# A change to a kernel

A Trainium2 kernel in Tile. Each change is traced through the code before it is run; then its result is given, and at the end why.

## The inputs

From the reference program:

~~~python
kernel_name = 'mk_seq_postln_d2_jaxref_r8_8b5587'
~~~

The reference program's inputs, by name, type and shape:

~~~text
L0_attn_x: float32 [16, 256, 128]
L0_attn_Wq: float32 [128, 128]
L0_attn_Wk: float32 [128, 128]
L0_attn_Wv: float32 [128, 128]
L0_attn_Eq: float32 [129, 8]
L0_attn_Ek: float32 [129, 8]
L0_attn_Ev: float32 [129, 8]
L0_ffn_Wqkv: float32 [6, 128, 3072]
L0_ffn_q_scale: float32 [6, 64]
L0_ffn_k_scale: float32 [6, 64]
L0_ffn_Wo: float32 [6, 1024, 128]
L0_ffn_ln_g: float32 [6, 128]
L0_ffn_ln_b: float32 [6, 128]
L0_ffn_W1: float32 [6, 128, 682]
L0_ffn_b1: float32 [6, 682]
L0_ffn_W2: float32 [6, 341, 128]
L0_ffn_b2: float32 [6, 128]
L1_attn_Wqkv: float32 [128, 384]
L1_attn_bqkv: float32 [384]
L1_attn_Wout: float32 [128, 128]
L1_attn_bout: float32 [128]
L1_ffn_gate_w: float32 [128, 8]
L1_ffn_w1: float32 [8, 128, 64]
L1_ffn_b1: float32 [8, 64]
L1_ffn_w2: float32 [8, 64, 128]
L1_ffn_b2: float32 [8, 128]
~~~

## The kernel

This version passes the check below. Parts that the changes do not touch are left out, as marked.

~~~python
import math
from contextlib import ExitStack
from types import SimpleNamespace
import numpy as np
import concourse.bass as bass
import concourse.tile as tile
from concourse import mybir
from concourse.masks import make_identity
from concourse._compat import with_exitstack
F32 = mybir.dt.float32
AF = mybir.ActivationFunctionType
ALU = mybir.AluOpType
AX = mybir.AxisListType
PSUM = bass.MemoryType.PSUM
DRAM = bass.MemoryType.DRAM
P = 128
NB, S, D = 16, 256, 128
NT = S // P
H, HD = 16, 8
MAXD = 64
NREL = 2 * MAXD + 1
NEXT = 2 * S - 1
NTAB = 2 * S - 16
DEPTH = 6
DH = 64
INNER = H * DH
DI = 341
WIN = 32
QK_SCALE = 8.0
NE, EC = 8, 64
LN_EPS = 1e-5
NEG = -1e30
ENGINES = (
# ... lines 34 to 38 left out
def shape_constants():
# ... lines 40 to 55 left out
    c["seld"] = np.tile(np.eye(HD, dtype=f), (16, 1))
# ... lines 57 to 88 left out
    c["lower"] = np.ascontiguousarray(np.tile(low.reshape(1, -1), (P, 1)))
    return {k: np.ascontiguousarray(v, dtype=f) for k, v in c.items()}
def bcast(ap, shape):
    return ap.to_broadcast(list(shape))
@with_exitstack
def transformer_kernel(ctx: ExitStack, tc: tile.TileContext, I, out: bass.AP):
    nc = tc.nc
    V, A, G, T = nc.vector, nc.scalar, nc.gpsimd, nc.tensor
    const = ctx.enter_context(tc.tile_pool(name="const", bufs=1))
    xp = ctx.enter_context(tc.tile_pool(name="xp", bufs=1))
    lnp = ctx.enter_context(tc.tile_pool(name="lnp", bufs=4))
    wp = ctx.enter_context(tc.tile_pool(name="wp", bufs=2))
    wq = ctx.enter_context(tc.tile_pool(name="wq", bufs=1))
    p2 = ctx.enter_context(tc.tile_pool(name="p2", bufs=2, space=PSUM))
    p1 = ctx.enter_context(tc.tile_pool(name="p1", bufs=4, space=PSUM))
    def big():
        return p2.tile([P, 1024], F32, name="big")
    def small():
        return p1.tile([P, 512], F32, name="small")
    flip = [0]
    def evac(o, i):
        flip[0] += 1
        if flip[0] % 3:
            A.copy(o, i)
        else:
            V.tensor_copy(o, i)
    ident = const.tile([P, P], F32, name="ident")
    make_identity(nc, ident)
    mhalf = const.tile([P, 1], F32, name="mhalf")
    V.memset(mhalf, -0.5)
    xb = [xp.tile([P, NT, D], F32, name=f"xb{b}") for b in range(NB)]
    def inv_sqrt(o, i):
        G.tensor_tensor(o, i, bcast(mhalf, i.shape), ALU.pow)
    def layernorm(o, i):
        st = lnp.tile([P, 6], F32, name="ln_st")
        V.bn_stats(st, i)
        mv = lnp.tile([P, 2], F32, name="ln_mv")
        V.bn_aggr(mv, st)
        ve = lnp.tile([P, 1], F32, name="ln_ve")
        V.tensor_scalar_add(ve, mv[:, 1:2], LN_EPS)
        rs = lnp.tile([P, 1], F32, name="ln_rs")
        inv_sqrt(rs, ve)
        V.tensor_scalar(o, i, mv[:, 0:1], rs, ALU.subtract, ALU.mult)
    def load_weights(i, what):
        if what in "qkv":
            at = "qkv".index(what) * INNER
            t = wq.tile([P, INNER], F32, name=f"w_{what}")
            nc.sync.dma_start(t, I["L0_ffn_Wqkv"][i, :, at : at + INNER])
        elif what == "o":
            t = wq.tile([P, INNER // P, D], F32, name="w_o")
            nc.sync.dma_start(t, I["L0_ffn_Wo"][i].rearrange("(c p) f -> p c f", p=P))
        elif what == "w1":
            t = wp.tile([P, 2 * DI], F32, name="w_1")
            nc.sync.dma_start(t, I["L0_ffn_W1"][i])
        else:
            t = wp.tile([P, 3, D], F32, name="w_2")
# ... lines 145 to 149 left out
    def load_layer(i):
        return {what: load_weights(i, what) for what in ("q", "k", "v", "o", "w1", "w2")}
    def in_order(first):
        last = {}
        for ins in list(nc.cur_bb.bb.instructions)[first:]:
            if ins.engine not in ENGINES:
                continue
            if ins.engine in last:
                tc.add_manual_dep(
# ... lines 159 to 166 left out
    env = SimpleNamespace(
        big=big,
        small=small,
        evac=evac,
        ident=ident,
        inv_sqrt=inv_sqrt,
        layernorm=layernorm,
# ... lines 174 to 178 left out
    with tc.tile_pool(name="xap", bufs=1) as xap:
        xa = [xap.tile([P, NT, D], F32, name=f"xa{b}") for b in range(NB)]
# ... lines 181 to 183 left out
def relative_attention(tc, I, xb, env):
    nc = tc.nc
    V, A, G, T = nc.vector, nc.scalar, nc.gpsimd, nc.tensor
    big, small, evac, ident = env.big, env.small, env.evac, env.ident
    layernorm = env.layernorm
    scale = 1.0 / HD**0.5
    with ExitStack() as ctx:
        tab = ctx.enter_context(tc.tile_pool(name="r_tab", bufs=1))
        xin = ctx.enter_context(tc.tile_pool(name="r_xin", bufs=2))
        def load_x(b):
            t = xin.tile([P, NT, D], F32, name="r_x")
            nc.sync.dma_start(t, I["L0_attn_x"][b].rearrange("(t p) f -> p t f", p=P))
            return t
        x_next = load_x(0)
        wv = tab.tile([P, D], F32, name="r_wv")
        nc.sync.dma_start(wv, I["L0_attn_Wv"])
        dmask = tab.tile([P, 16], F32, name="r_dmask")
        nc.sync.dma_start(dmask, I["dmask"])
        seld = tab.tile([P, HD], F32, name="r_seld")
        nc.sync.dma_start(seld, I["seld"])
        wrep, wpad = {}, {}
        tq = tab.tile([P, NTAB], F32, name="r_tq")
        tk = tab.tile([P, NTAB], F32, name="r_tk")
        pp = tab.tile([P, NT, S], F32, name="r_pp")
        tv = tab.tile([P, 384, HD], F32, name="r_tv")
        with tc.tile_pool(name="r_setup", bufs=1) as su, tc.tile_pool(
            name="r_dram", bufs=1, space=DRAM
        ) as dr:
            for n, src in (("q", "L0_attn_Wq"), ("k", "L0_attn_Wk")):
                w = su.tile([P, D], F32, name=f"r_w{n}")
                nc.sync.dma_start(w, I[src])
                wrep[n] = tab.tile([P, H, 16, HD], F32, name=f"r_wrep{n}")
                V.tensor_copy(
                    wrep[n],
                    bcast(w.rearrange("p (h d) -> p h d", h=H).unsqueeze(2), (P, H, 16, HD)),
                )
                wpad[n] = tab.tile([P, 4, 4, 32], F32, name=f"r_wpad{n}")
# ... lines 221 to 225 left out
            for n in ("Eq", "Ek"):
                lo = su.tile([P, HD], F32, name=f"r_{n}lo")
                hi = su.tile([1, HD], F32, name=f"r_{n}hi")
# ... lines 229 to 231 left out
            for n in ("c_asc", "c_desc"):
                lo = su.tile([P, NEXT], F32, name=f"r_{n}lo")
                hi = su.tile([1, NEXT], F32, name=f"r_{n}hi")
# ... lines 235 to 237 left out
            sel = su.tile([HD, 16, P], F32, name="r_sel")
            nc.sync.dma_start(sel, I["sel"].rearrange("d (g m) -> d g m", g=16))
            sumsel = su.tile([P, 8, P], F32, name="r_sumsel")
            nc.sync.dma_start(sumsel, I["sumsel"].rearrange("p (g m) -> p g m", g=8))
            tkq = su.tile([P, NTAB], F32, name="r_tkq")
            def toeplitz(dst, n, c):
                ps = small()
                T.matmul(ps[0:HD, 0:NEXT], lhsT=em[n][0], rhs=cc[c][0], start=True, stop=False)
                T.matmul(ps[0:HD, 0:NEXT], lhsT=em[n][1], rhs=cc[c][1], start=False, stop=True)
                ext = su.tile([HD, NEXT], F32, name=f"r_ext{n}{c}")
                V.tensor_copy(ext, ps[0:HD, 0:NEXT])
# ... lines 249 to 261 left out
            prod = su.tile([P, NTAB], F32, name="r_prod")
# ... lines 263 to 275 left out
            anti = su.tile([P, P], F32, name="r_anti")
            nc.sync.dma_start(anti, I["anti"])
            ev = I["L0_attn_Ev"]
            evx = dr.tile([NEXT, HD], F32, name="r_evx")
            first = S - 1 - MAXD
            last = NEXT - first - NREL
            nc.sync.dma_start(evx[0:first], bcast(ev[0:1], (first, HD)))
            nc.sync.dma_start(evx[first : first + NREL], ev)
            nc.sync.dma_start(evx[first + NREL : NEXT], bcast(ev[NREL - 1 : NREL], (last, HD)))
            win = su.tile([P, 384 * HD], F32, name="r_win")
            nc.sync.dma_start(
# ... lines 287 to 295 left out
        one = ctx.enter_context(tc.tile_pool(name="r_one", bufs=1))
        two = ctx.enter_context(tc.tile_pool(name="r_two", bufs=2))
        layer0 = None
        for b in range(NB):
# ... lines 300 to 305 left out
            for t in range(NT):
                T.transpose(ps[:, t * P : (t + 1) * P], x[:, t, :], ident)
            xT = two.tile([P, S], F32, name="r_xT")
            V.tensor_copy(xT, ps[:, 0:S])
            qk = {}
            for n in ("q", "k"):
# ... lines 312 to 320 left out
                qk[n] = one.tile([P, 4, S], F32, name=f"r_{n}P")
# ... lines 322 to 331 left out
            v = one.tile([P, NT, D], F32, name="r_v")
            A.copy(v.rearrange("p t f -> p (t f)"), ps[:, 0 : NT * D])
            kd = one.tile([P, H, S], F32, name="r_kd")
            for h0 in range(0, H, 4):
# ... lines 336 to 344 left out
                V.tensor_mul(
                    kd[:, h0 : h0 + 4, :].rearrange("p h (g j) -> p (h g) j", j=16),
                    ps.rearrange("p (a j) -> p a j", j=16),
                    bcast(dmask.unsqueeze(1), (P, 64, 16)),
                )
            for lc in range(NT):
                L = slice(lc * P, (lc + 1) * P)
                qd = one.tile([P, H, P], F32, name="r_qd")
                for h0 in range(0, H, 8):
# ... lines 354 to 362 left out
                    V.tensor_mul(
                        qd[:, h0 : h0 + 8, :].rearrange("p h (g j) -> p (h g) j", j=16),
                        ps.rearrange("p (a j) -> p a j", j=16),
                        bcast(dmask.unsqueeze(1), (P, 64, 16)),
                    )
                rk = one.tile([P, NT, H, P], F32, name="r_rk")
                for mc in range(NT):
                    for g0 in range(0, 8, 4):
# ... lines 371 to 382 left out
                        V.tensor_add(
# ... lines 384 to 386 left out
                            ps,
                            bcast(
                                pp[:, mc, ls : ls + 64]
                                .rearrange("p (g j) -> p g j", j=16)
                                .unsqueeze(2),
                                (P, 4, H, 16),
                            ),
                        )
                rq = one.tile([P, H, S], F32, name="r_rq")
# ... lines 396 to 410 left out
                pT = one.tile([P, NT, H, P], F32, name="r_pT")
                den = two.tile([P, H], F32, name="r_den")
                def logits(a):
# ... lines 414 to 423 left out
                    lg = two.tile([P, 4, S], F32, name="r_lg")
                    V.tensor_add(lg, ps, rq[:, hs, :])
                    ps = big().rearrange("p (g s) -> p g s", g=4)
                    for g in range(4):
                        for mc in range(NT):
                            T.transpose(
                                ps[:, g, mc * P : (mc + 1) * P], rk[:, mc, 4 * a + g, :], ident
                            )
                    V.tensor_add(lg, ps, lg)
                    mx = two.tile([P, 4], F32, name="r_mx")
                    V.tensor_reduce(mx, lg, AX.X, ALU.max, negate=True)
                    nb = two.tile([P, 4], F32, name="r_nb")
                    V.tensor_scalar_mul(nb, mx, scale)
                    pr = two.tile([P, 4, S], F32, name="r_pr")
                    for g in range(4):
                        A.activation(
                            pr[:, g, :],
                            lg[:, g, :],
                            AF.Exp,
                            bias=nb[:, g : g + 1],
                            scale=scale,
                            accum_out=den[:, 4 * a + g : 4 * a + g + 1],
                        )
                    return pr
                prs = {}
                for a in range(5):
                    if a < 4:
                        prs[a] = logits(a)
                    if a:
                        for mc in range(NT):
                            ps = small().rearrange("p (g s) -> p g s", g=4)
                            for g in range(4):
                                T.transpose(
                                    ps[:, g, :], prs[a - 1][:, g, mc * P : (mc + 1) * P], ident
                                )
                            A.copy(pT[:, mc, 4 * a - 4 : 4 * a, :], ps)
                z = one.tile([P, H, P], F32, name="r_z")
                for g0 in range(0, 8, 4):
# ... lines 462 to 468 left out
                                rhs=pT[:, mc, :, 16 * (g0 + g) : 16 * (g0 + g + 1)],
                                start=(mc == 0),
                                stop=(mc == NT - 1),
                            )
                    V.tensor_mul(
                        z[:, :, 16 * g0 : 16 * g0 + 64].rearrange("p h (g j) -> p g h j", j=16),
                        ps,
                        bcast(dmask.unsqueeze(1).unsqueeze(1), (P, 4, H, 16)),
                    )
                ps = small()
                for h in range(H):
                    o = ps[:, h * HD : (h + 1) * HD]
                    for mc in range(NT):
                        T.matmul(
                            o,
                            lhsT=pT[:, mc, h, :],
                            rhs=v[:, mc, h * HD : (h + 1) * HD],
                            start=(mc == 0),
                            stop=False,
                        )
                    T.matmul(o, lhsT=z[:, h, :], rhs=seld, start=False, stop=True)
                rd = two.tile([P, H], F32, name="r_rd")
                V.reciprocal(rd, den)
                y = two.tile([P, H, HD], F32, name="r_y")
                V.tensor_mul(
                    y,
                    ps[:, 0:D].rearrange("p (h d) -> p h d", h=H),
                    bcast(rd.unsqueeze(2), (P, H, HD)),
                )
                yf = y.rearrange("p h d -> p (h d)")
                V.tensor_add(yf, yf, x[:, lc, :])
                layernorm(xb[b][:, lc, :], yf)
        return layer0
def local_layers(tc, I, xa, xb, layer0, env):
    nc = tc.nc
    V, A, G, T = nc.vector, nc.scalar, nc.gpsimd, nc.tensor
    big, small, evac, ident = env.big, env.small, env.evac, env.ident
    HF = DH // 2
    NP = H // 2
    with ExitStack() as octx:
        cst = octx.enter_context(tc.tile_pool(name="w_cst", bufs=1))
        rot = cst.tile([P, 4, NT, DH], F32, name="w_rot")
        nc.sync.dma_start(rot, I["rot"].rearrange("p (a t d) -> p a t d", a=4, t=NT))
        band = [cst.tile([P, 2 * WIN], F32, name=f"w_band{t}") for t in range(NT)]
        for t in range(NT):
            nc.sync.dma_start(band[t], I[f"band{t}"])
        V.tensor_scalar_mul(rot[:, 0:2], rot[:, 0:2], QK_SCALE)
        sc = {}
        for n in ("q", "k"):
            sc[n] = cst.tile([P, DEPTH, DH], F32, name=f"w_{n}s")
            nc.sync.dma_start(
                sc[n].rearrange("p i d -> p (i d)"),
                I[f"L0_ffn_{n}_scale"].rearrange("i d -> (i d)").partition_broadcast(P),
            )
        b2 = cst.tile([P, DEPTH, D], F32, name="w_b2")
        nc.sync.dma_start(
            b2.rearrange("p i d -> p (i d)"),
            I["L0_ffn_b2"].rearrange("i d -> (i d)").partition_broadcast(P),
        )
        lng = cst.tile([P, DEPTH], F32, name="w_lng")
        lnb = cst.tile([P, DEPTH], F32, name="w_lnb")
        b1 = cst.tile([P, DEPTH, 2, 3], F32, name="w_b1")
        with nc.allow_non_contiguous_dma(reason="small vectors, one element per partition"):
            nc.sync.dma_start(lng, I["L0_ffn_ln_g"].rearrange("i p -> p i"))
            nc.sync.dma_start(lnb, I["L0_ffn_ln_b"].rearrange("i p -> p i"))
            for s in range(2):
                for c in range(3):
                    n = min(P, DI - c * P)
                    o = s * DI + c * P
                    nc.sync.dma_start(
                        b1[0:n, :, s, c], I["L0_ffn_b1"][:, o : o + n].rearrange("i p -> p i")
                    )
        one = octx.enter_context(tc.tile_pool(name="a_one", bufs=1))
        two = octx.enter_context(tc.tile_pool(name="a_two", bufs=2))
        thr = octx.enter_context(tc.tile_pool(name="a_thr", bufs=3))
        fou = octx.enter_context(tc.tile_pool(name="a_fou", bufs=4))
        NTL = NB * NT
        N = DEPTH * NTL
        weights = [layer0] + [dict() for _ in range(DEPTH - 1)]
        tabs = [None] * DEPTH
        st = [dict() for _ in range(N)]
        xin, xs_of, kT_of, ffn = {}, {}, {}, {}
        def where(m):
            i, n = divmod(m, NTL)
            return i, n // NT, n % NT
        def source(i, b):
            return (xb if i == 0 else xa)[b]
        def both_tables():
            A.add_instruction(
                mybir.InstLoadActFuncSet(
                    name=nc.get_next_instruction_name(),
                    engine=mybir.EngineType.Activation,
                    ins=[],
                    outs=[],
                    act_func_set_id=6,
                )
            )
        def power(v, y):
            A.activation(y, v, AF.Ln)
            A.activation(y, y, AF.Exp, scale=-0.5)
            G.tensor_mul(v, v, y)
            G.tensor_mul(v, v, y)
            G.tensor_scalar(v, v, -0.5, 1.5, ALU.mult, ALU.add)
            G.tensor_mul(y, v, y)
        def shifted(src, pool, name):
            xt = pool.tile([P, NT, D], F32, name=name)
            hf = D // 2
            nc.sync.dma_start(xt[:, :, 0:hf], src[:, :, 0:hf])
            nc.sync.dma_start(xt[1:P, :, hf:D], src[0 : P - 1, :, hf:D])
            nc.sync.dma_start(xt[0:1, 1, hf:D], src[P - 1 : P, 0, hf:D])
            G.memset(xt[0:1, 0, hf:D], 0.0)
            return xt
        def tables(i):
            tabs[i] = {}
            for n, at in (("q", 0), ("k", 2)):
                s_ = sc[n][:, i, :]
                ta = two.tile([P, NT, DH], F32, name=f"a_ta{n}")
                tb = two.tile([P, NT, DH], F32, name=f"a_tb{n}")
                G.tensor_mul(ta, rot[:, at], bcast(s_.unsqueeze(1), (P, NT, DH)))
                for lo, hi in ((0, HF), (HF, 0)):
                    G.tensor_mul(
                        tb[:, :, lo : lo + HF],
                        rot[:, at + 1, :, lo : lo + HF],
                        bcast(s_[:, hi : hi + HF].unsqueeze(1), (P, NT, HF)),
                    )
                tabs[i][n] = (ta, tb)
        def fetch(m):
            i, b, t = where(m)
            if t == 0:
                xin[m] = shifted(source(i, b), two, "a_xt")
        def inputs(m):
            i, b, t = where(m)
            if t == 0:
                if b == 0:
                    tables(i)
                xt = xin.pop(m)
                xs = thr.tile([P, NT, P + DH], F32, name="a_xs")
                ps = small()
                for k in range(NT):
                    T.transpose(ps[:, k * P : (k + 1) * P], xt[:, k, :], ident)
                A.copy(xs[:, :, 0:P], ps[:, 0:S].rearrange("p (t s) -> p t s", t=NT))
                G.tensor_copy(xs[:, :, P : P + DH], xs[:, :, 0:DH])
                xs_of[i, b] = xs
        def ahead(m, what):
            i, n = divmod(m, NTL)
            if n == NTL - 1 and i + 1 < DEPTH:
                for x in what:
                    weights[i + 1][x] = env.load_weights(i + 1, x)
        def project(m, j):
            i, b, t = where(m)
            ta, tb = tabs[i]["qk"[j]]
            ps = big()
            for c in range(2):
                T.matmul(
                    ps[:, c * 512 : (c + 1) * 512],
                    lhsT=xs_of[i, b][:, t, 0:P],
                    rhs=weights[i]["qk"[j]][:, c * 512 : (c + 1) * 512],
                    start=True,
                    stop=True,
                )
            ps3 = ps.rearrange("p (h d) -> p h d", h=H)
            u = two.tile([P, H, DH], F32, name=f"a_u{j}")
            r = one.tile([P, H, DH], F32, name=f"a_r{j}")
            sq = one.tile([P, H, DH], F32, name=f"a_sq{j}")
            A.activation(sq, ps3, AF.Square)
            V.tensor_mul(u, ps3, bcast(ta[:, t].unsqueeze(1), (P, H, DH)))
            swapped = bass.AP(
                ps.tensor, ps.offset + HF, [list(ps.ap[0]), [DH, H], [-HF, 2], [1, HF]]
            )
            V.tensor_mul(
                r.rearrange("p h (s e) -> p h s e", s=2),
                swapped,
                bcast(tb[:, t].rearrange("p (s e) -> p s e", s=2).unsqueeze(1), (P, H, 2, HF)),
            )
            G.tensor_add(u, u, r)
            st[m]["u", j], st[m]["sq", j] = u, sq
            ahead(m, "qk"[j])
        def lengths(m):
            ss = two.tile([P, 2, H], F32, name="a_ss")
            for j in range(2):
                V.tensor_reduce(ss[:, j], st[m]["sq", j], AX.X, ALU.add)
            st[m]["ss"] = ss
        def normalise(m):
            ss = st[m]["ss"]
            G.tensor_scalar_max(ss, ss, 1e-24)
            y = two.tile([P, 2, H], F32, name="a_y")
            power(ss, y)
            for j in range(2):
                u = st[m]["u", j]
                G.tensor_mul(u, u, bcast(y[:, j].unsqueeze(2), (P, H, DH)))
        def project_v(m):
            i, b, t = where(m)
            xs = xs_of[i, b]
            va = thr.tile([P, 2, NP, DH], F32, name="a_va")
            vb = thr.tile([P, 2, NP, DH], F32, name="a_vb")
            wv = weights[i]["v"].rearrange("p (c e d) -> p c e d", c=NP, e=2)
            for e in range(2):
                ps = small()
                T.matmul(
                    ps,
                    lhsT=xs[:, t, DH * e : DH * e + P],
                    rhs=wv[:, :, e, :],
                    start=True,
                    stop=True,
                )
                A.copy(va[:, e].rearrange("p c d -> p (c d)"), ps)
            if t == 0:
                G.memset(vb[0:WIN, 0], 0.0)
                G.memset(vb[DH : DH + WIN, 1], 0.0)
            else:
                before = st[m - 1]["va"]
                nc.sync.dma_start(vb[0:WIN, 0], before[P - WIN : P, 0])
                nc.sync.dma_start(vb[DH : DH + WIN, 1], before[WIN:DH, 1])
            nc.sync.dma_start(vb[WIN:P, 0], va[0 : P - WIN, 0])
            nc.sync.dma_start(vb[0:WIN, 1], va[P - WIN : P, 1])
            nc.sync.dma_start(vb[WIN:DH, 1], va[0:WIN, 1])
            nc.sync.dma_start(vb[DH + WIN : P, 1], va[DH : DH + WIN, 1])
            st[m]["va"], st[m]["vb"] = va, vb
            ahead(m, "v")
        def turn(m, j):
            i, b, t = where(m)
            if j == 0:
                dst = two.tile([P, NP, P], F32, name="a_qT")
                st[m]["qT"] = dst
            else:
                if t == 0:
                    kT_of[i, b] = two.tile([P, NP, WIN + S], F32, name="a_kT")
                    G.memset(kT_of[i, b][:, :, 0:WIN], 0.0)
                dst = kT_of[i, b][:, :, WIN + t * P : WIN + (t + 1) * P]
            u = st[m]["u", j].rearrange("p h d -> p (h d)")
            for c in range(2):
                ps = small().rearrange("p (c s) -> p c s", c=4)
                for k in range(4):
                    o = (4 * c + k) * P
                    T.transpose(ps[:, k, :], u[:, o : o + P], ident)
                if j == 1 and c == 1:
                    V.tensor_copy(dst[:, 4 * c : 4 * c + 4], ps)
                else:
                    A.copy(dst[:, 4 * c : 4 * c + 4], ps)
        def logits(m):
            i, b, t = where(m)
            qT, kT = st[m]["qT"], kT_of[i, b]
            ps = big().rearrange("p (s c k) -> p s c k", s=2, c=NP)
            for c in range(NP):
                for win in range(4):
                    for e in range(2):
                        q0 = WIN * win
                        T.matmul(
                            ps[q0 : q0 + WIN, (e + win // 2) % 2, c, :],
                            lhsT=qT[DH * e : DH * (e + 1), c, q0 : q0 + WIN],
                            rhs=kT[DH * e : DH * (e + 1), c, t * P + q0 : t * P + q0 + 2 * WIN],
                            start=True,
                            stop=True,
                        )
            pr = two.tile([P, H, DH], F32, name="a_pr")
            V.tensor_add(
                pr.rearrange("p (c s) k -> p c s k", s=2),
                ps.rearrange("p s c k -> p c s k"),
                bcast(band[t].unsqueeze(1).unsqueeze(1), (P, NP, 2, DH)),
            )
            nb = two.tile([P, H], F32, name="a_nb")
            V.tensor_reduce(nb, pr, AX.X, ALU.max, negate=True)
            den = two.tile([P, H], F32, name="a_den")
            st[m].update(pr=pr, nb=nb, den=den)
        def exponentials(m, h0, h1):
            s_ = st[m]
            for h in range(h0, h1):
                A.activation(
                    s_["pr"][:, h],
                    s_["pr"][:, h],
                    AF.Exp,
                    bias=s_["nb"][:, h : h + 1],
                    accum_out=s_["den"][:, h : h + 1],
                )
        def turn_weights(m):
            pT = two.tile([P, NP, P], F32, name="a_pT")
            pr = st[m]["pr"].rearrange("p (c s) k -> p c (s k)", c=NP)
            for c in range(2):
                ps = small().rearrange("p (c s) -> p c s", c=4)
                for k in range(4):
                    T.transpose(ps[:, k, :], pr[:, 4 * c + k, :], ident)
                A.copy(pT[:, 4 * c : 4 * c + 4], ps)
            st[m]["pT"] = pT
        def values(m):
            pT = st[m]["pT"]
            ps = big().rearrange("p (e c d) -> p e c d", e=2, c=NP)
            for c in range(NP):
                for win in range(4):
                    for e in range(2):
                        r0 = DH * ((e + win // 2) % 2)
                        q0 = WIN * win
                        vx = st[m]["va" if win % 2 else "vb"]
                        T.matmul(
                            ps[q0 : q0 + WIN, e, c, :],
                            lhsT=pT[r0 : r0 + DH, c, q0 : q0 + WIN],
                            rhs=vx[r0 : r0 + DH, e, c, :],
                            start=True,
                            stop=True,
                        )
            st[m]["po"] = ps
        def divide(m):
            rd = two.tile([P, NP, 2], F32, name="a_rd")
            den = st[m]["den"].rearrange("p (c s) -> p c s", s=2)
            V.reciprocal(rd[0:DH], den[0:DH])
            for e in range(2):
                V.reciprocal(rd[DH:P, :, e], den[DH:P, :, 1 - e])
            o = two.tile([P, NP, 2, DH], F32, name="a_o")
            V.tensor_mul(
                o,
                st[m]["po"].rearrange("p e c d -> p c e d"),
                bcast(rd.unsqueeze(3), (P, NP, 2, DH)),
            )
            st[m]["o"] = o.rearrange("p c e d -> p c (e d)")
        def turn_values(m):
            oT = one.tile([P, NP, P], F32, name="a_oT")
            for c in range(2):
                ps = small().rearrange("p (c s) -> p c s", c=4)
                for k in range(4):
                    T.transpose(ps[:, k, :], st[m]["o"][:, 4 * c + k, :], ident)
                A.copy(oT[:, 4 * c : 4 * c + 4], ps)
            st[m]["oT"] = oT
        def output(m):
            i, b, t = where(m)
            ps = small()
            for c in range(NP):
                T.matmul(
                    ps[:, 0:D],
                    lhsT=st[m]["oT"][:, c, :],
                    rhs=weights[i]["o"][:, c, :],
                    start=(c == 0),
                    stop=(c == NP - 1),
                )
            V.tensor_add(xa[b][:, t, :], ps[:, 0:D], source(i, b)[:, t, :])
            if m:
                st[m - 1].clear()
            ahead(m, ("o", "w1", "w2"))
            if t == NT - 1:
                ffn[i, b] = {"x": shifted(xa[b], fou, "f_xt")}
        def group(step):
            def of(m):
                i, n = divmod(m, NTL)
                if n % 4 == 3:
                    step(i, n // 4)
            return of
        W = 2 * S
        def f_norm(i, g):
            f = ffn[i, 2 * g]
            tiles = [ffn[i, 2 * g + k // NT]["x"][:, k % NT, :] for k in range(2 * NT)]
            mv = two.tile([P, 2 * NT, 2], F32, name="f_mv")
            for k, x in enumerate(tiles):
                s6 = two.tile([P, 6], F32, name="f_st")
                V.bn_stats(s6, x)
                V.bn_aggr(mv[:, k], s6)
            ve = two.tile([P, 2 * NT], F32, name="f_ve")
            G.tensor_scalar_add(ve, mv[:, :, 1], LN_EPS)
            rs = two.tile([P, 2 * NT], F32, name="f_rs")
            power(ve, rs)
            f.update(tiles=tiles, mv=mv, rs=rs)
        def f_turn(i, g):
            f = ffn[i, 2 * g]
            ps = small()
            for k, x in enumerate(f["tiles"]):
                V.tensor_scalar(
                    x, x, f["mv"][:, k, 0:1], f["rs"][:, k : k + 1], ALU.subtract, ALU.mult
                )
                T.transpose(ps[:, k * P : (k + 1) * P], x, ident)
            xn = two.tile([P, W], F32, name="f_xn")
            A.activation(xn, ps, AF.Identity, bias=lnb[:, i : i + 1], scale=lng[:, i : i + 1])
            f["xn"] = xn
        def f_gate(i, g):
            f, w = ffn[i, 2 * g], weights[i]
            hT = one.tile([P, 3, W], F32, name="f_hT")
            for c in range(3):
                n = min(P, DI - c * P)
                ps = small()
                T.matmul(
                    ps[0:n],
                    lhsT=w["w1"][:, DI + c * P : DI + c * P + n],
                    rhs=f["xn"],
                    start=True,
                    stop=True,
                )
                A.activation(hT[0:n, c], ps[0:n], AF.Gelu, bias=b1[0:n, i, 1, c : c + 1])
            both_tables()
            f["hT"] = hT
        def f_lin(i, g):
            f, w = ffn[i, 2 * g], weights[i]
            for c in range(3):
                n = min(P, DI - c * P)
                ps = small()
                T.matmul(
                    ps[0:n],
                    lhsT=w["w1"][:, c * P : c * P + n],
                    rhs=f["xn"],
                    start=True,
                    stop=True,
                )
                h = f["hT"][0:n, c]
                V.scalar_tensor_tensor(h, ps[0:n], b1[0:n, i, 0, c : c + 1], h, ALU.add, ALU.mult)
        def f_out(i, g):
            f, w = ffn[i, 2 * g], weights[i]
            ps = small()
            for k in range(2 * NT):
                for c in range(3):
                    n = min(P, DI - c * P)
                    T.matmul(
                        ps[:, k * D : (k + 1) * D],
                        lhsT=f["hT"][0:n, c, k * P : (k + 1) * P],
                        rhs=w["w2"][0:n, c, :],
                        start=(c == 0),
                        stop=(c == 2),
                    )
            for k in range(2):
                x = xa[2 * g + k]
                xw = two.tile([P, NT, D], F32, name="f_xw")
                G.tensor_add(xw, x, bcast(b2[:, i].unsqueeze(1), (P, NT, D)))
                V.tensor_add(x, ps[:, k * S : (k + 1) * S].rearrange("p (t d) -> p t d", t=NT), xw)
            del ffn[i, 2 * g], ffn[i, 2 * g + 1]
        STEPS = (
            (2, logits),
            (0, project, 0),
            (2, exponentials, 0, 4),
            (0, project, 1),
            (3, turn_weights),
# ... lines 893 to 921 left out
def causal_attention(tc, I, xa, xb, env):
    nc = tc.nc
    V, A, G, T = nc.vector, nc.scalar, nc.gpsimd, nc.tensor
    big, small, evac, ident = env.big, env.small, env.evac, env.ident
    layernorm = env.layernorm
    scale = 1.0 / math.sqrt(HD)
    with ExitStack() as ctx:
        cst = ctx.enter_context(tc.tile_pool(name="c_cst", bufs=1))
        two = ctx.enter_context(tc.tile_pool(name="c_two", bufs=2))
        thr = ctx.enter_context(tc.tile_pool(name="c_thr", bufs=4))
        wqkv = cst.tile([P, 3 * D], F32, name="c_wqkv")
        nc.sync.dma_start(wqkv, I["L1_attn_Wqkv"])
        wout = cst.tile([P, D], F32, name="c_wout")
        nc.sync.dma_start(wout, I["L1_attn_Wout"])
        mask = cst.tile([P, NT, S], F32, name="c_mask")
        nc.sync.dma_start(mask, I["causal"].rearrange("p (t s) -> p t s", t=NT))
        bv = cst.tile([P, D], F32, name="c_bv")
        nc.sync.dma_start(bv, I["L1_attn_bqkv"][2 * D : 3 * D].partition_broadcast(P))
        bo = cst.tile([P, D], F32, name="c_bo")
        nc.sync.dma_start(bo, I["L1_attn_bout"].partition_broadcast(P))
        wpad, bias = {}, {}
        for n, at in (("q", 0), ("k", D)):
            wpad[n] = cst.tile([P, 4, 4, 32], F32, name=f"c_wpad{n}")
# ... lines 945 to 949 left out
            bias[n] = cst.tile([P, 4], F32, name=f"c_b{n}")
            V.memset(bias[n], 0.0)
            with nc.allow_non_contiguous_dma(reason="small vectors, one element per partition"):
                for a in range(4):
                    o = at + 32 * a
# ... lines 955 to 959 left out
        def project(b):
            for t in range(NT):
                y = two.tile([P, D], F32, name="c_y0")
# ... lines 963 to 965 left out
            for t in range(NT):
                T.transpose(ps[:, t * P : (t + 1) * P], xb[b][:, t, :], ident)
            xT = two.tile([P, S], F32, name="c_xT")
            A.copy(xT, ps[:, 0:S])
            qk = {}
            for n in ("q", "k"):
# ... lines 972 to 980 left out
                qk[n] = two.tile([P, 4, S], F32, name=f"c_{n}P")
                bb = bcast(bias[n].unsqueeze(2), (P, 4, S))
                V.scalar_tensor_tensor(
                    qk[n], ps, 1.0 if n == "q" else scale, bb, ALU.mult, ALU.add
                )
            ps = small()
# ... lines 987 to 994 left out
            v = two.tile([P, NT, D], F32, name="c_v")
            V.tensor_add(
                v,
                ps[:, 0 : NT * D].rearrange("p (t f) -> p t f", t=NT),
                bcast(bv.unsqueeze(1), (P, NT, D)),
            )
            return qk, v
        def weights(qk, lc, a, den):
# ... lines 1003 to 1011 left out
            lg = thr.tile([P, 4, S], F32, name="c_lg")
            V.tensor_add(lg, ps, bcast(mask[:, lc].unsqueeze(1), (P, 4, S)))
            nb = thr.tile([P, 4], F32, name="c_nb")
            V.tensor_reduce(nb, lg, AX.X, ALU.max, negate=True)
            for g in range(4):
                A.activation(
                    lg[:, g, :],
                    lg[:, g, :],
                    AF.Exp,
                    bias=nb[:, g : g + 1],
                    accum_out=den[:, 4 * a + g : 4 * a + g + 1],
                )
            return lg
        def transposed(lg, a, pT):
            for mc in range(NT):
                ps = small().rearrange("p (g s) -> p g s", g=4)
                for g in range(4):
                    T.transpose(ps[:, g, :], lg[:, g, mc * P : (mc + 1) * P], ident)
                evac(pT[:, mc, 4 * a : 4 * a + 4, :], ps)
        def finish(b, lc, v, pT, den):
# ... lines 1032 to 1041 left out
            rd = two.tile([P, H], F32, name="c_rd")
            V.reciprocal(rd, den)
            o = two.tile([P, H, HD], F32, name="c_o")
            V.tensor_mul(
                o,
                ps[:, 0:D].rearrange("p (h d) -> p h d", h=H),
                bcast(rd.unsqueeze(2), (P, H, HD)),
            )
            ps = small()
            T.transpose(ps[:, 0:P], o.rearrange("p h d -> p (h d)"), ident)
            oT = two.tile([P, P], F32, name="c_oT")
            A.copy(oT, ps[:, 0:P])
            ps = small()
            T.matmul(ps[:, 0:D], lhsT=oT, rhs=wout, start=True, stop=True)
            xw = two.tile([P, D], F32, name="c_xw")
            G.tensor_add(xw, xb[b][:, lc, :], bo)
            y = two.tile([P, D], F32, name="c_y1")
# ... lines 1059 to 1061 left out
        def catch_up(n):
            while len(behind) > n:
                b, lc, a, v, lg, pT, den = behind.pop(0)
                transposed(lg, a, pT)
                if a == 3:
                    finish(b, lc, v, pT, den)
        ready = project(0)
        for b in range(NB):
            qk, v = ready
            for lc in range(NT):
                pT = two.tile([P, NT, H, P], F32, name="c_pT")
                den = two.tile([P, H], F32, name="c_den")
# ... lines 1074 to 1079 left out
def experts(tc, I, xa, out, env):
    nc = tc.nc
    V, A, G, T = nc.vector, nc.scalar, nc.gpsimd, nc.tensor
    big, small, evac, ident = env.big, env.small, env.evac, env.ident
    layernorm = env.layernorm
    NC = NE // 2
    NG = NB // 2
    NK = 2 * NT
    W = 2 * S
    with ExitStack() as ctx:
        cst = ctx.enter_context(tc.tile_pool(name="e_cst", bufs=1))
        two = ctx.enter_context(tc.tile_pool(name="e_two", bufs=2))
        thr = ctx.enter_context(tc.tile_pool(name="e_thr", bufs=3))
        gw = cst.tile([P, NE], F32, name="e_gw")
        nc.sync.dma_start(gw, I["L1_ffn_gate_w"])
        w1 = cst.tile([P, NE, EC], F32, name="e_w1")
        nc.sync.dma_start(w1, I["L1_ffn_w1"].rearrange("e d h -> d e h"))
        w2 = cst.tile([P, NC, D], F32, name="e_w2")
        nc.sync.dma_start(w2, I["L1_ffn_w2"].rearrange("(c e) h d -> (e h) c d", e=2))
        b1 = cst.tile([P, NC], F32, name="e_b1")
        with nc.allow_non_contiguous_dma(reason="small vectors, one element per partition"):
            nc.sync.dma_start(b1, I["L1_ffn_b1"].rearrange("(c e) h -> (e h) c", e=2))
        b2 = cst.tile([NE, D], F32, name="e_b2")
        nc.sync.dma_start(b2, I["L1_ffn_b2"])
        esel = cst.tile([NE, NC, P], F32, name="e_esel")
        nc.sync.dma_start(esel, I["esel"].rearrange("e (c m) -> e c m", c=NC))
        lower = cst.tile([P, NE, NE], F32, name="e_lower")
        nc.sync.dma_start(lower, I["lower"].rearrange("p (a b) -> p a b", a=NE))
        xTs, wTs = [], []
        for g in range(NG):
            tiles = [xa[2 * g + k // NT][:, k % NT, :] for k in range(NK)]
            ps = small()
            for k in range(NK):
                T.transpose(ps[:, k * P : (k + 1) * P], tiles[k], ident)
            xT = cst.tile([P, W], F32, name=f"e_xT{g}")
            A.copy(xT, ps)
# ... lines 1116 to 1125 left out
            gt = two.tile([P, NK, NE], F32, name="e_gt")
            V.tensor_copy(gt, ps[:, 0 : NK * NE].rearrange("p (k e) -> p k e", k=NK))
            mx = two.tile([P, NK], F32, name="e_mx")
            V.tensor_reduce(mx, gt, AX.X, ALU.max)
            V.tensor_sub(gt, gt, bcast(mx.unsqueeze(2), (P, NK, NE)))
            A.activation(gt, gt, AF.Exp)
            sm = two.tile([P, NK], F32, name="e_sm")
            V.tensor_reduce(sm, gt, AX.X, ALU.add)
            V.reciprocal(sm, sm)
            V.tensor_mul(gt, gt, bcast(sm.unsqueeze(2), (P, NK, NE)))
            wt = two.tile([P, NK, NE], F32, name="e_wt")
            for k in range(NK):
                mine = bcast(gt[:, k].unsqueeze(2), (P, NE, NE))
                other = bcast(gt[:, k].unsqueeze(1), (P, NE, NE))
                gr = thr.tile([P, NE, NE], F32, name="e_gr")
                V.tensor_tensor(gr, other, mine, ALU.is_gt)
                eq = thr.tile([P, NE, NE], F32, name="e_eq")
                V.tensor_tensor(eq, other, mine, ALU.is_equal)
                G.tensor_mul(eq, eq, lower)
                G.tensor_add(gr, gr, eq)
                V.tensor_reduce(wt[:, k], gr, AX.X, ALU.add)
            V.tensor_scalar(wt, wt, 1.5, None, ALU.is_lt)
            V.tensor_mul(gt, gt, wt)
            V.tensor_reduce(sm, gt, AX.X, ALU.add)
            V.tensor_mul(wt, wt, bcast(sm.unsqueeze(2), (P, NK, NE)))
            ps = small()
            for k in range(NK):
                T.transpose(ps[0:NE, k * P : (k + 1) * P], wt[:, k, :], ident)
            wT = cst.tile([NE, W], F32, name=f"e_wT{g}")
            V.tensor_copy(wT, ps[0:NE])
            wTs.append(wT)
        for g in range(NG):
            xT, wT = xTs[g], wTs[g]
            hT = two.tile([P, NC, W], F32, name="e_hT")
            for c in range(NC):
# ... lines 1161 to 1168 left out
                gl = thr.tile([P, W], F32, name="e_gl")
# ... lines 1170 to 1173 left out
            for k in range(NK):
                ps = small()
                for c in range(NC):
                    T.matmul(
# ... lines 1178 to 1180 left out
                        start=(c == 0),
                        stop=False,
                    )
                T.matmul(
                    ps[:, 0:D], lhsT=wT[:, k * P : (k + 1) * P], rhs=b2, start=False, stop=True
                )
                b, t = 2 * g + k // NT, k % NT
                y = thr.tile([P, D], F32, name="e_y")
                V.tensor_add(y, ps[:, 0:D], xa[b][:, t, :])
                o = thr.tile([P, D], F32, name="e_o")
                layernorm(o, y)
                nc.sync.dma_start(out[b, t * P : (t + 1) * P, :], o)
_INS = [
# ... lines 1194 to 1199 left out
_OUT = ((NB, S, D), "float32")
def kernel(**inputs):
    import concourse.bacc as _bacc
    from concourse.bass_utils import run_bass_kernel_spmd as _run
    nc = _bacc.Bacc("TRN2", target_bir_lowering=False, num_devices=1)
    given = {name: np.ascontiguousarray(inputs[name]) for name in _INS}
    given.update(shape_constants())
    arrays, args = {}, {}
    for name, a in given.items():
        arrays[f"in_{name}_dram"] = a
        args[name] = nc.dram_tensor(
# ... lines 1211 to 1213 left out
    out = nc.dram_tensor(
# ... lines 1215 to 1221 left out
~~~

## The check

Each version is built for the chip and then run in the instruction-level simulator with its race detector on. The run must end, and the outputs must be finite and agree with the reference within bounds. A version can fail by a data race, a semaphore race, a deadlock, NaN or inf, wrong values, a read of memory that it has not written, or a refusal by the build. The simulator fills memory that was never written with NaN and refuses most reads of bytes that still belong to an earlier tile. Tile gives a tile its slot at its first write; tiles of one tag take their slots in the order in which the code first writes them, while other ready work may be reordered; a deadlock over slots is found when the kernel is built.

## Change 1, to the kernel above

~~~diff
--- before.py
+++ after.py
@@ -628,8 +628,8 @@
                 )
             ps3 = ps.rearrange("p (h d) -> p h d", h=H)
             u = two.tile([P, H, DH], F32, name=f"a_u{j}")
-            r = one.tile([P, H, DH], F32, name=f"a_r{j}")
-            sq = one.tile([P, H, DH], F32, name=f"a_sq{j}")
+            r = two.tile([P, H, DH], F32, name=f"a_r{j}")
+            sq = one.tile([P, H, DH], F32, name=f"a_sq")
             A.activation(sq, ps3, AF.Square)
             V.tensor_mul(u, ps3, bcast(ta[:, t].unsqueeze(1), (P, H, DH)))
             swapped = bass.AP(
@@ -640,8 +640,8 @@
                 swapped,
                 bcast(tb[:, t].rearrange("p (s e) -> p s e", s=2).unsqueeze(1), (P, H, 2, HF)),
             )
-            G.tensor_add(u, u, r)
             st[m]["u", j], st[m]["sq", j] = u, sq
+            st[m]['r',j]=r
             ahead(m, "qk"[j])
         def lengths(m):
             ss = two.tile([P, 2, H], F32, name="a_ss")
@@ -655,6 +655,8 @@
             power(ss, y)
             for j in range(2):
                 u = st[m]["u", j]
+                G.tensor_mul(u, u, bcast(y[:, j].unsqueeze(2), (P, H, DH)))
+                u = st[m]['r', j]
                 G.tensor_mul(u, u, bcast(y[:, j].unsqueeze(2), (P, H, DH)))
         def project_v(m):
             i, b, t = where(m)
@@ -700,7 +702,10 @@
                 ps = small().rearrange("p (c s) -> p c s", c=4)
                 for k in range(4):
                     o = (4 * c + k) * P
-                    T.transpose(ps[:, k, :], u[:, o : o + P], ident)
+                    T.matmul(ps[:, k, :], lhsT=u[:, o : o + P], rhs=ident, is_transpose=True, start=(k == 0), stop=False)
+                for k in range(4):
+                    o = (4 * c + k) * P
+                    T.matmul(ps[:, k, :], lhsT=st[m]['r', j].rearrange('p h d -> p (h d)')[:, o : o + P], rhs=ident, is_transpose=True, start=False, stop=(k == 3))
                 if j == 1 and c == 1:
                     V.tensor_copy(dst[:, 4 * c : 4 * c + 4], ps)
                 else:
@@ -721,13 +726,10 @@
                             stop=True,
                         )
             pr = two.tile([P, H, DH], F32, name="a_pr")
-            V.tensor_add(
-                pr.rearrange("p (c s) k -> p c s k", s=2),
-                ps.rearrange("p s c k -> p c s k"),
-                bcast(band[t].unsqueeze(1).unsqueeze(1), (P, NP, 2, DH)),
-            )
             nb = two.tile([P, H], F32, name="a_nb")
-            V.tensor_reduce(nb, pr, AX.X, ALU.max, negate=True)
+            for h in range(H):
+                V.tensor_tensor_reduce(pr[:, h], ps[:, h % 2, h // 2, :], band[t], 1.0, -3e38, ALU.add, ALU.max, nb[:, h : h + 1])
+            V.tensor_scalar_mul(nb, nb, -1.0)
             den = two.tile([P, H], F32, name="a_den")
             st[m].update(pr=pr, nb=nb, den=den)
         def exponentials(m, h0, h1):
~~~

### Trace

**Step 1. Hunks.**
1. `project`: `r` moves to pool `two` (tags `a_r0`, `a_r1`, two slots each). `sq` loses its per-`j` tag and becomes `a_sq` in `one`, a single slot.
2. `project`: `G.tensor_add(u, u, r)` goes and `st[m]['r',j]=r` comes.
3. `normalise`: a second GpSimd multiply scales `r` by `y[:, j]`.
4. `turn`: eight `is_transpose` matmuls per `small()` bank, four from `u`, four from `r`, with one start and one stop.
5. `logits`: one add and one reduce become 16 `tensor_tensor_reduce` and a multiply by -1.

**Step 2. Who writes and reads `r`.** The name `st[m]['r', j]` is set in `project(m, j)` and read in `normalise(m)` and `turn(m, j)`. Those are also the readers of `st[m]["u", j]`. The swapped multiply writes all of `r`: 16 heads, two halves, 32 elements. `u` has two slots per `j` and `r` now has two, first written one instruction after `u` and last read in the same `turn`. The lifetimes match, so `r` asks for no more slots than `u` already uses. Algebraically (u+r)·y becomes u·y + r·y. `sq` comes from `ps3`, so the lengths do not change.

**Step 3. Space.** Per partition, `r` goes from 8192 to 16384 bytes and `sq` from 8192 to 4096, a growth of 4096.
The printed tiles of the local phase before the change are:
- xb and xa 32768, wp 14016, wq 16384, const and lnp 1056, cst 8928
- `one` 26624 (r 8192, sq 8192, oT 4096, hT 6144)
- `two` 81024, `thr` 29184, `fou` 4096

The total is 214080, and 218176 after. The Trainium skill (SBUF page) gives 224 KiB active and about 208 KiB (212992) usable after the descriptor scratch. The passing total already exceeds 212992, so the reserve in this build must be smaller than that full deduction. 218176 lies 11200 below 229376. The exact limit is not printed, so a refusal remains possible but is not shown.

**Step 4. The single `a_sq` slot: what happens for m = 0?** `project(0, 0)` runs `A.activation(sq, ps3, AF.Square)` and takes the only slot. `project(0, 1)` runs the same line on a new tile of the same tag, so that write must wait until the first tile is released. The release needs every accessor of the first tile, and one is in `lengths(0)`:
`V.tensor_reduce(ss[:, j], st[m]["sq", j], AX.X, ALU.add)` with j = 0.
`lengths` loops over both `j` in one call, so it is traced after both projections. The first tile is still live in code order when the second is first written. Square(j=1) on ScalarE therefore needs reduce(j=0) on VectorE, an instruction from a later step. The same pair recurs at a middle m and at the last m = 191.

**Step 5. Can the reduce move ahead?** By its own data it needs only Square(j=0) and the slot of `a_ss`. If work may be reordered freely, the scheduler can issue reduce(j=0) while Square(j=1) waits, and the cycle does not close.
The kernel however has `in_order(first)`, which walks `nc.cur_bb.bb.instructions`, keeps `last` per engine and calls `tc.add_manual_dep`. That chains each listed engine's instructions in code order. Its remaining lines, the `ENGINES` list and its call site are left out. The hand-made `STEPS` interleaving has a purpose if these layers are pinned this way, but no printed line confirms the call.

**Step 6. With pinned order, is there a path from Square(j=1) back to reduce(j=0)?** ScalarE stops at Square(j=1), so every later ScalarE instruction waits behind it. VectorE still does `project(0,1)`'s two multiplies, which read only PSUM and the tables. It then proceeds to whatever precedes `lengths`.
`STEPS` prints `(0, project, 1)` followed by `(3, turn_weights)`, so `lengths` is not immediately next. `turn_weights` ends in `A.copy(pT...)`, which sits behind the blocked Square. `values` needs that `pT`, and `divide` reads `po` on VectorE. If `divide`, or another VectorE reader of such results, precedes `lengths`, this closes:
Square(1) → copy pT → values → divide → reduce(0) → release of `a_sq` → Square(1).
A second route is PSUM. `small()` has four slots. `turn_weights` holds two until ScalarE copies them, and further `small()` users drained by ScalarE can exhaust the rest before a VectorE reader. In the warm-up trips stage 3 has no work; the full pipeline does.
Lines 893 to 921 hold the rest of `STEPS`, so the position of `lengths` is not printed. If it precedes such readers, Square(1) is merely delayed. The slot inversion itself is certain, while the closing of the cycle is likely but not proven.

**Step 7. Accumulating transposes.** Per bank, k=0 starts and clears the bits of the 2 KiB bank. k=1 to 3 find clear bits and overwrite. The four `r` passes then find set bits and should add. The Trainium skill (PSUM page) says an fp32 transpose sets the bits, and says "never accumulates" only of 1- or 2-byte elements. For adding by fp32 transposes it does not say so expressly. Operand order `in.T @ identity` is right with `lhsT=u`, `rhs=ident`. If the mode overwrote instead, q and k would keep only the `r` part and the values would be wrong. This is a second, weaker risk.

**Step 8. `logits` operands.** Head h = 2c+s reads `ps[:, h % 2, h // 2, :]`, which agrees with the old `(c s)` mapping. One input is PSUM and one (`band[t]`) is SBUF, so the limit of one PSUM tensor on VectorE is kept. Each call writes its own `nb` column before the multiply by -1, and `exponentials` reads `nb` afterwards. (ps+band)·1.0 with a max seeded at -3e38 equals the old maximum, if the positional arguments mean scale, seed, op0, op1, accumulator. The signature is not printed. All 16 columns and all of `pr` are written, so no unwritten read arises.

**Step 9. The removed add.** GpSimd no longer merges `r` into `u`. `normalise` multiplies each in place, and the second transposes follow by tile dependency. The consumers in `turn` read both, so no term is lost if the adds in PSUM occur.

**Step 10. Weighing.** The strongest suspicion is the shared single-slot `a_sq`: its first tile is read in `lengths` after the second tile must be written. With per-engine code order, the likely result is a slot cycle found during the build, ahead of any numeric effect. It hinges on left-out lines, as does the space limit. Transpose accumulation comes next, giving wrong values. The forecast is a deadlock, with moderate confidence.

Verdict before the run: it deadlocks (chance of passing: 27 in 100).

### Result

The version deadlocked.

~~~text
DeadlockException: Deadlock detected!
Tile w_q_20405 (needed by I-20406, InstDMACopy from kernel.py::136) is waiting for a slot of tag 'w_q' (without tag= or offset=, a tile's tag is its name) of pool 'wq' (bufs=1); all of that tag's slots are held by w_q_953.
Tile w_k_20420 (needed by I-20421, InstDMACopy from kernel.py::136) is waiting for a slot of tag 'w_k' (without tag= or offset=, a tile's tag is its name) of pool 'wq' (bufs=1); all of that tag's slots are held by w_k_955.
Tile w_v_21119 (needed by I-21120, InstDMACopy from kernel.py::136) is waiting for a slot of tag 'w_v' (without tag= or offset=, a tile's tag is its name) of pool 'wq' (bufs=1); all of that tag's slots are held by w_v_957.
Tile w_o_21926 (needed by I-21927, InstDMACopy from kernel.py::139) is waiting for a slot of tag 'w_o' (without tag= or offset=, a tile's tag is its name) of pool 'wq' (bufs=1); all of that tag's slots are held by w_o_959.
Tile w_1_32287 (needed by I-32288, InstDMACopy from kernel.py::142) is waiting for a slot of tag 'w_1' (without tag= or offset=, a tile's tag is its name) of pool 'wp' (bufs=2); all of that tag's slots are held by w_1_21928, w_1_961.
Tile w_2_32289 (needed by I-32290, InstDMACopy from kernel.py::145) is waiting for a slot of tag 'w_2' (without tag= or offset=, a tile's tag is its name) of pool 'wp' (bufs=2); all of that tag's slots are held by w_2_21930, w_2_963.
Tile a_xt_11676 (needed by I-11677, InstDMACopy from kernel.py::576) is waiting for a slot of tag 'a_xt' (without tag= or offset=, a tile's tag is its name) of pool 'a_two' (bufs=2); all of that tag's slots are held by a_xt_11065, a_xt_11201.
Tile a_sq_11100 (needed by I-11101, InstActivation from kernel.py::633) is waiting for a slot of tag 'a_sq' (without tag= or offset=, a tile's tag is its name) of pool 'a_one' (bufs=1); all of that tag's slots are held by a_sq_11091.
[cut]
~~~

## Trying a fix

Step 4 found it: a_sq_11091 holds the only a_sq slot, so a_sq_11100, the Square at I-11101, waits for the reduce in lengths; the other printed waits, in a cut message, likely follow. Reducing inside project frees the slot before the next Square and keeps it shared.

~~~diff
--- before.py
+++ after.py
@@ -641,15 +641,15 @@
                 bcast(tb[:, t].rearrange("p (s e) -> p s e", s=2).unsqueeze(1), (P, H, 2, HF)),
             )
-            st[m]["u", j], st[m]["sq", j] = u, sq
+            if j == 0:
+                st[m]["ss"] = two.tile([P, 2, H], F32, name="a_ss")
+            V.tensor_reduce(st[m]["ss"][:, j], sq, AX.X, ALU.add)
+            st[m]["u", j] = u
             st[m]['r',j]=r
             ahead(m, "qk"[j])
         def lengths(m):
-            ss = two.tile([P, 2, H], F32, name="a_ss")
-            for j in range(2):
-                V.tensor_reduce(ss[:, j], st[m]["sq", j], AX.X, ALU.add)
-            st[m]["ss"] = ss
+            ss = st[m]["ss"]
+            G.tensor_scalar_max(ss, ss, 1e-24)
         def normalise(m):
             ss = st[m]["ss"]
-            G.tensor_scalar_max(ss, ss, 1e-24)
             y = two.tile([P, 2, H], F32, name="a_y")
             power(ss, y)
~~~

Each a_sq tile is now written and last read inside one project call, so the next Square waits only on earlier code. a_ss lives longer, but within the life of a_u0, which also has two slots. Space does not change. The clamp moves to lengths, ahead of normalise. The accumulating fp32 transposes and the argument order of tensor_tensor_reduce were hidden by the deadlock and remain the main risk. Chance of passing: 66 in 100.

The patched version passed the check.

The run confirms that reducing inside `project` ends the deadlock with `a_sq` in one slot; the patched version was not run on a chip. It cures the fault. Given up is an overlap: Square(j=1) must wait for VectorE's reduce(j=0), and that reduce is pinned among the projection's instructions. Another place to mend is the tag: one per `j` costs 4096 bytes, which by the printed tiles would bring the local phase to 216832, above the 212992 that step 3 gives as usable. The clamp's move was not tested alone.

## Why change 1 failed

The rule comes from the code and the message: a tile whose reader is traced after the next first write of its tag needs a second slot, unless that reader can be ordered ahead of the write. Before the change each `j` had its own tag, and that version passed with one slot per tag. So, if the order is pinned, no other tile of that tag was written between a tile's Square and its reduce, and `lengths(0)` comes before `project(1, 0)`.

The inversion becomes a cycle if reduce(0) sits behind work that needs the blocked Square. Likely: `in_order` keeps each engine in code order. Tile also orders accesses of two engines to one PSUM bank of a tensor. VectorE's two multiplies in `project(0, 1)` read the `ps` that the blocked Square reads before them in the code, so they wait for it, and reduce(0), traced after them on VectorE, waits behind them. The position of `lengths` in `STEPS` is not printed, and the printed part of the message does not name this link.

On a chip. The build stops while the instructions are being ordered, so no program exists and nothing reaches a chip.

The trace in hindsight. The trace's forecast was right. Step 4 decided it: Square(j=1) needs reduce(j=0), from a later step.

Step 3 is false in "wp 14016": `w_1` is 2728 bytes, padded 2752, and `w_2` 1536, so two slots each give 8576. The totals are 208640 before and 212736 after, so "The passing total already exceeds 212992" is false too. By the printed tiles the version fits by about 100 bytes, as does the patched version, and the conclusion that the reserve must be smaller falls with it.

Step 6 looked for the cycle in "the full pipeline", through `turn_weights`, `values` and `divide`. Counting ids from the first `a_xt` holder through tables, transposes and projection places the stall at m = 0, and none of these comes before `lengths(0)`, since their data depend on its result. So its sentence that Square(1) is "merely delayed" if `lengths` precedes such readers is false for this run. Its sentence that VectorE "still does" the two multiplies of `project(0,1)` is false too under Tile's ordering of two engines on one PSUM bank: they wait for the blocked Square. Its path rested on the left-out `STEPS`, and steps 5 and 6 on `in_order`'s left-out call.

The patched version keeps the accumulating transposes and `tensor_tensor_reduce`, so the simulator settles steps 7 and 8 for the check; the chip was not run.

To carry over. When a change merges two tags of a single-buffer pool into one, check whether any reader of the first tile is traced after the first write of the second, and whether that reader can be ordered ahead of it.
